# A change to a kernel

A Trainium2 kernel in Tile for eight cores. Each change is traced through the code before it is run; then its result is given, and at the end why.

## The inputs

From the reference program:

~~~python
kernel_name = 'mk_adj_ffn_d1_adj_r2_e0c368'
~~~

The reference program's inputs, by name, type and shape, before any split over the cores:

~~~text
x: bfloat16 [128, 64, 128]
adj: bfloat16 [64, 64]
L0_gnn_W1: bfloat16 [256, 128]
L0_gnn_b1: bfloat16 [256]
L0_gnn_g1: bfloat16 [256]
L0_gnn_be1: bfloat16 [256]
L0_gnn_W2: bfloat16 [128, 256]
L0_gnn_b2: bfloat16 [128]
L0_gnn_g2: bfloat16 [128]
L0_gnn_be2: bfloat16 [128]
L0_ffn_router_w: bfloat16 [8, 128]
L0_ffn_w1: bfloat16 [8, 341, 128]
L0_ffn_w2: bfloat16 [8, 128, 341]
L0_ffn_w3: bfloat16 [8, 341, 128]
~~~

## The kernel

This version passes the check below. Parts that the changes do not touch are left out, as marked.

~~~python
import concourse.bass as bass
import concourse.tile as tile
from concourse import mybir
from concourse.libnrt import PhysicalAddress, fabric_of
from concourse.replica_groups import get_dma_mask_from_physical, logical_to_physical_core_id
BF = mybir.dt.bfloat16
F32 = mybir.dt.float32
AF = mybir.ActivationFunctionType
ALU = mybir.AluOpType
AX = mybir.AxisListType
ET = mybir.EngineType
EPS = 1e-5
TOK = 1024
NT = 8
E, H, C = 8, 341, 128
T, Q = 11, 31
# ... lines 17 to 22 stand in the diff
    nc = tc.nc
    with (
        tc.sbuf_pool(name="const", bufs=1) as cp,
        tc.sbuf_pool(name="act", bufs=4) as wp,
        tc.psum_pool(name="ps", bufs=1) as pp,
        tc.manual_schedule(engines={ET.PE, ET.Activation, ET.DVE, ET.Pool, ET.SP}),
    ):
        body(tc, nc, ins, outs[0], cp, wp, pp)
def body(tc, nc, ins, out, cp, wp, pp):
    V, S, G, PE = nc.vector, nc.scalar, nc.gpsimd, nc.tensor
    group = [list(range(8))]
    def sb(shape, dt, name, pool=cp, **kw):
        return pool.tile(shape, dt, name=name, **kw)
    def psum(name, tag, dt):
        return pp.tile([128, 512 if dt is F32 else 1024], dt, name=name, tag=tag, bufs={"g": 6, "w": 1, "d": 1}[tag])
    def psg(name, dt=F32):
        return psum(name, "g", dt)
    def psw(name, dt=F32):
        return psum(name, "w", dt)
    def psd(name, dt=F32):
        return psum(name, "d", dt)
    x_tok = sb([128, NT, C], BF, "x_tok")
    adj = sb([128, 64], BF, "adj")
    xr = ins["x"].rearrange("b n c -> (b n) c").rearrange("(t p) c -> p t c", p=128)
    w1n = sb([128, 2, 128], BF, "w1n")
    w2n = sb([128, 256], BF, "w2n")
    rwn = sb([8, 128], BF, "rwn")
    bn = sb([128, 6], BF, "bn")
    nat = {nm: sb([KP, NG, T * C], BF, nm + "nat") for nm in ("w1", "w3")}
    nat["w2"] = sb([C, E, H], BF, "w2nat")
    for t in (0, 2):
        nc.sync.dma_start(out=x_tok[:, t:t + 2, :], in_=xr[:, t:t + 2, :])
    nc.sync.dma_start(out=w1n[:], in_=ins["L0_gnn_W1"].rearrange("(j p) c -> p j c", p=128))
    for t in (4, 6):
        nc.sync.dma_start(out=x_tok[:, t:t + 2, :], in_=xr[:, t:t + 2, :])
    nc.sync.dma_start(out=w2n[:], in_=ins["L0_gnn_W2"][:, :])
    nc.sync.dma_start(out=rwn[:], in_=ins["L0_ffn_router_w"][:, :])
    for nm in ("w1", "w3"):
        nc.sync.dma_start(
            out=nat[nm][:],
            in_=ins["L0_ffn_" + nm].rearrange("e h c -> (e h c)").rearrange("(g p f) -> p g f", g=NG, p=KP))
    rank = nc.sync.partition_id()
    epsc = sb([128, 1], F32, "epsc")
    V.memset(epsc[:], EPS)
    warm = sb([128, 1], F32, "warm")
    S.activation(warm[:], epsc[:], AF.Sqrt)
    ones_f = sb([128, 128], F32, "ones_f")
    id_f = sb([128, 128], F32, "id_f")
    id2 = sb([64, 2, 64], F32, "id2")
    a64 = sb([64, 2, 64], F32, "a64")
    mhalf = sb([128, 4], F32, "mhalf")
    V.memset(mhalf[:], -0.5)
    G.memset(ones_f[:], 1.0)
    G.affine_select(out=id_f[:], in_=ones_f[:], compare_op=ALU.is_equal, fill=0.0, base=0,
                    pattern=[[-1, 128]], channel_multiplier=1)
    G.dma_start(out=adj[:], in_=ins["adj"][:, :].unsqueeze(0).to_broadcast([2, 64, 64]))
    G.dma_start(out=bn[:, 0:2], in_=ins["L0_gnn_g1"].rearrange("(j p) -> p j", p=128))
    G.dma_start(out=bn[:, 2:4], in_=ins["L0_gnn_be1"].rearrange("(j p) -> p j", p=128))
    jmat = sb([128, 1], BF, "jmat")
    V.memset(jmat[:], 1.0 / C)
    ident = sb([128, 128], BF, "ident")
    V.tensor_copy(ident[:], id_f[:])
    offd = sb([128, 64], BF, "offd")
    for pb in (slice(0, 64), slice(64, 128)):
        V.tensor_scalar(offd[pb, :], id_f[pb, pb], -1.0, 1.0, ALU.mult, ALU.add)
    cmat = sb([128, 128], BF, "cmat")
    V.tensor_scalar(cmat[:], id_f[:], -1.0 / C, None, ALU.add)
    def keep_warm(ps, n):
        for _ in range(n):
            PE.matmul(ps[:, 0:128], lhsT=ident[:], rhs=ident[:], start=True, stop=True)
    idle0 = psw("idle0")
    keep_warm(idle0, 13)
    twice = lambda m: m.unsqueeze(1).to_broadcast([64, 2, 64])
    flat = lambda m: m.rearrange("p a b -> p (a b)")
    V.tensor_copy(id2[:], twice(id_f[0:64, 0:64]))
    dg = psg("dg")
    st = sb([128, NT, 6], F32, "st")
    mv = sb([128, NT, 2], F32, "mv")
    rstd = sb([128, NT], F32, "rstd")
    xTn = sb([128, 2, 512], BF, "xTn")
    w1T = sb([128, 256], BF, "w1T_gnn")
    w1c = sb([128, 256], BF, "w1c")
    w2T = sb([128, 264], BF, "w2T_gnn")
    gs = sb([128, NT, 256], BF, "gs")
# ... lines 107 to 116 left out
    def ln_sqrt(hf):
        sl = slice(4 * hf, 4 * hf + 4)
        S.activation(rstd[:, sl], mv[:, sl, 1], AF.Sqrt, bias=epsc[:, 0:1], scale=1.0)
    def ln_rec(hf):
        sl = slice(4 * hf, 4 * hf + 4)
        V.reciprocal(rstd[:, sl], rstd[:, sl])
    xT_ps = [psd("xT_ps0", BF), psg("xT_ps1", BF)]
    def x_trans(ts):
        for t in ts:
            PE.transpose(xT_ps[t // 4][:, t % 4 * 128:(t % 4 + 1) * 128], x_tok[:, t, :], ident[:])
    g_ps = {}
    def lin1(t):
        if t % 2 == 0:
            g_ps[t] = psg(f"g{t}")
        g = g_ps[t // 2 * 2][:, (t % 2) * 256:(t % 2) * 256 + 256]
        g_ps[t, 0] = g
        PE.matmul(g, lhsT=xTn[:, t // 4, (t % 4) * 128:(t % 4 + 1) * 128], rhs=w1c[:], start=True, stop=True)
    def lin1_out(t, eng):
        if eng is S:
            S.activation(gs[:, t, :], g_ps[t, 0], AF.Identity, scale=rstd[:, t:t + 1])
        else:
            eng.tensor_scalar(gs[:, t, :], g_ps[t, 0], rstd[:, t:t + 1], None, ALU.mult)
    x_trans(range(4))
    keep_warm(idle0, 1)
    wt_ps = psg("wt_ps", BF)
    for j in range(2):
        PE.transpose(wt_ps[:, j * 128:(j + 1) * 128], w1n[:, j, :], ident[:])
    keep_warm(idle0, 2)
    x_trans(range(4, 6))
    S.copy(xTn[:, 0, :], xT_ps[0][:, 0:512])
    for t in range(4):
        ln_stats(t)
    G.tensor_tensor(a64[:], twice(adj[0:64, :]), id2[:], ALU.add)
    for t in range(4):
        ln_aggr(t)
    ln_sqrt(0)
    V.scalar_tensor_tensor(junk[:], adj[:], 1.0, offd[:], ALU.mult, ALU.mult, accum_out=rsum[:])
    PE.matmul(dg[:, 0:1], lhsT=flat(a64[:]), rhs=ones_f[0:64, 0:1], start=True, stop=True)
    S.copy(w1T[:], wt_ps[:, 0:256])
    S.activation(dinv[:], dg[:, 0:1], AF.Sqrt, bias=rsum[:, 0:1], scale=1.0)
    ln_stats(4)
    ln_rec(0)
    for t in (5, 6):
        ln_stats(t)
    w1c_ps = psg("w1c_ps")
    PE.matmul(w1c_ps[:, 0:256], lhsT=cmat[:], rhs=w1T[:], start=True, stop=True)
    S.copy(w1c[:], w1c_ps[:, 0:256])
    x_trans(range(6, 8))
    keep_warm(psg("idle1"), 2)
    V.reciprocal(dinv[:], dinv[:])
    V.tensor_scalar(ahs[:, 1, :], a64[:, 0, :], dinv[0:64, 0:1], None, ALU.mult)
    ln_stats(7)
    for t in range(4, 8):
        ln_aggr(t)
    for t in range(4):
        lin1(t)
    ahT_ps = psw("ahT_ps")
    for b in range(2):
        PE.matmul(ahT_ps[:, 64 * b:64 * b + 64], lhsT=flat(ahs[:, 1 - b:3 - b, :]), rhs=id_f[0:64, 0:64],
                  start=True, stop=True)
    S.copy(xTn[:, 1, :], xT_ps[1][:, 0:512])
    lin1_out(0, S)
    lin1_out(1, S)
    lin1_out(2, V)
    lin1_out(3, V)
    ln_sqrt(1)
    S.activation(ahT[:], ahT_ps[:, 0:128], AF.Identity, scale=dinv[:, 0:1])
    S.dma_start(out=nat["w2"][:], in_=ins["L0_ffn_w2"].rearrange("e c h -> c e h"))
    ln_rec(1)
    for t in range(4, 8):
        lin1(t)
    for j in range(2):
        PE.transpose(wt_ps[:, 256 + j * 128:256 + (j + 1) * 128], w2n[:, j * 128:(j + 1) * 128], ident[:])
    PE.transpose(wt_ps[:, 512:520], rwn[:], ident[0:8, 0:8])
    for t in range(4, 8):
        lin1_out(t, S)
    S.copy(w2T[:], wt_ps[:, 256:520])
    h_ps = [[None, None], [None, None]]
    st1 = sb([128, 2, 2, 6], F32, "st1")
    for nh in range(2):
        for j in range(2):
            p = psg(f"h{j}{nh}")
            for t in range(4):
                PE.matmul(p[:, t * 128:(t + 1) * 128], lhsT=gs[:, 4 * nh + t, j * 128:(j + 1) * 128], rhs=ahT[:],
                          start=True, stop=True)
            V.bn_stats(st1[:, j, nh, :], p[:])
            h_ps[j][nh] = p
    G.dma_start(out=bn[:, 4:5], in_=ins["L0_gnn_g2"].rearrange("(j p) -> p j", p=128))
    G.dma_start(out=bn[:, 5:6], in_=ins["L0_gnn_be2"].rearrange("(j p) -> p j", p=128))
    xT = sb([128, 2, 512], BF, "xT")
    def reorder(eng, dst, src, **kw):
        d = dst.rearrange("c (a b p) -> c a p b", a=2, b=2)
        s = src.rearrange("c (a p b) -> c a p b", a=2, b=2)
        if kw:
# ... lines 211 to 229 stand in the diff
        with tc.collective(replica_groups=group, shared_outs=[rcv[:]], sems=1, stream=name) as cc:
            inc = cc.remote_dma_broadcast_einops(rcv[:], src, remote_sem=cc.sems[0], repeat="R p f -> S p R f")
            cc.wait_inc(cc.sems[0], inc, acquire=[rcv[:]])
        return rcv
    for hf in range(2):
        G.tensor_copy(xT[:, hf, :].rearrange("c (a b p) -> c a p b", a=2, b=2),
# ... lines 236 to 267 stand in the diff
    gm1 = sb([128, 2], F32, "gm1")
    bi1 = sb([128, 2], F32, "bi1")
    nbe1 = sb([128, 1], F32, "nbe1")
    V.tensor_scalar(nbe1[:], bnf[:, 3:4], -1.0, None, ALU.mult)
    for j in range(2):
        V.bn_aggr(mv1[:, j, :], r1[:, :, 12 * j:12 * j + 12])
    S.activation(sd1[:], mv1[:, :, 1], AF.Sqrt, bias=epsc[:, 0:1], scale=1.0)
    V.tensor_tensor(gm1[:], mv1[:, :, 0], bnf[:, 0:2], ALU.mult)
    V.scalar_tensor_tensor(bi1[:, 0:1], sd1[:, 0:1], bnf[:, 2:3], gm1[:, 0:1], ALU.mult, ALU.subtract)
    V.scalar_tensor_tensor(bi1[:, 1:2], sd1[:, 1:2], nbe1[:, 0:1], gm1[:, 1:2], ALU.mult, ALU.add)
    V.reciprocal(rs1[:], sd1[:])
# ... lines 279 to 285 stand in the diff
        S.activation(u[:, 0, sl], h_ps[0][nh][:], AF.Relu, bias=bi1[:, 0:1], scale=bnf[:, 0:1])
        V.tensor_scalar(u[:, 1, sl], h_ps[1][nh][:], bnf[:, 1:2], bi1[:, 1:2], ALU.mult, ALU.max)
    ob = sb([128, 2, 512], BF, "ob")
    st2 = sb([128, 2, 6], F32, "st2")
    mvl = sb([128, 2], F32, "mvl")
    nml = sb([128, 1], F32, "nml")
    o_ps = []
    for nh in range(2):
        p = psg(f"o{nh}")
        for j in range(2):
            PE.matmul(p[:], lhsT=w2s[:, j, :],
                      rhs=u[:, j, nh * 512:(nh + 1) * 512], start=(j == 0), stop=(j == 1))
        V.bn_stats(st2[:, nh, :], p[:])
# ... lines 299 to 323 stand in the diff
    s2 = sb([128, 1], F32, "s2")
    dmg = sb([128, 1], F32, "dmg")
# ... lines 326 to 334 stand in the diff
    V.scalar_tensor_tensor(dmg[:], mvl[:, 0:1], mv2[:, 0:1], bnf[:, 4:5], ALU.subtract, ALU.mult)
    V.reciprocal(rs2[:], sd2[:])
    V.scalar_tensor_tensor(t2b[:], dmg[:], rs2[:, 0:1], bnf[:, 5:6], ALU.mult, ALU.add)
    V.tensor_scalar(cms[:], cmg[:], rs2[:, 0:1], None, ALU.mult)
# ... lines 339 to 463 stand in the diff
    orow = out.rearrange("b n c -> (b n) c").rearrange("(r h a p b) c -> h a p r (b c)", r=8, h=2, a=2, b=2)
    def evac(hf, a0, a1):
        S.copy(yo[hf][:, a0 * 256:a1 * 256], y[hf][a0][:, 0:(a1 - a0) * 256])
    def send(cc, pieces):
        for arm in tc.SwitchCoreId([ET.Pool], n=128):
            r = arm.logical % 8
            dst = PhysicalAddress.from_phys(logical_to_physical_core_id(rank0(arm)))
            for k, hf, a0, a1 in pieces:
                cs = slice(a0 * 256, a1 * 256)
                g = gath[:, :, hf, cs]
                if r == 0:
                    if k == 0:
                        cc.wait_entry_barrier(synchronizes=[gath[:]])
                    cc.wait_inc(cc.sems[k], sum(
                        get_dma_mask_from_physical(logical_to_physical_core_id(arm.logical + q),
                                                   arm.pa.phys).bit_count() for q in range(1, 8)), acquire=[g])
                else:
                    cc.remote_dma(g[:, r, :], yo[hf][:, cs], remote_sem=cc.sems[k], pid=dst.pnc, routing_id=dst.rid,
                                  dma_engine_mask=get_dma_mask_from_physical(arm.pa.phys, dst.phys))
        pairs = [(hf, a, slice(a * 256, (a + 1) * 256)) for _, hf, a0, a1 in pieces for a in range(a0, a1)]
        with tc.If(rank == 0):
            for hf, a, ca in pairs:
# ... lines 486 to 593 stand in the diff
~~~

## The check

Each version is built for the chip and then run in the instruction-level simulator with its race detector on. The run must end, and the outputs must be finite and agree with the reference within bounds. A version can fail by a data race, a semaphore race, a deadlock, NaN or inf, wrong values, a read of memory that it has not written, or a refusal by the build. The simulator fills memory that was never written with NaN and refuses most reads of bytes that still belong to an earlier tile. Tile gives a tile its slot at its first write; tiles of one tag take their slots in the order in which the code first writes them, while other ready work may be reordered; a deadlock over slots is found when the kernel is built. The race detector takes semaphore waits and drains, with what follows from them, as order. Queue order serves between TensorE's matmuls and transposes, except in the row-tile case below; on another engine it does not order a compute instruction's write after an earlier compute instruction's read, whatever the distance. It also counts as data races, when nothing orders them, two engines on one PSUM bank and 32-partition quadrant, reads included; two matmuls from different row tiles of one tiling mode into one bank and quadrant; and two Pool instructions in which different Q7 cores both read or both write the same 16 partitions, the cores being counted from each operand's start partition. A wait on an engine's compute instruction covers its earlier compute instructions. Most reads of SBUF or PSUM bytes last written under another tensor's name are refused, padding included.

## Change 1, to the kernel above

~~~diff
--- before.py
+++ after.py
@@ -17,6 +17,8 @@
 NG = 2
 KP = 124
 NCH = NG * T
+HU = 114
+CAP = 64
 def input_shard_spec():
     return {"x": (("core_a", "core_b", "hbm"), None, None)}
 def kernel(tc, ins, outs):
@@ -211,19 +213,36 @@
             eng.activation(d, s, AF.Identity, **kw)
         else:
             eng.copy(d, s)
-    wT = {"w1": sb([128, NCH, KP], BF, "w1T"), "w3": sb([128, NCH, KP], BF, "w3T"), "w2": sb([KP, NCH, C], BF, "w2T")}
-    def wtrans(nm, j0, ps):
+    wT = {nm: sb([128, E, 3 * HU], BF, nm + "T") for nm in ("w1", "w3")}
+    w2p = sb([C, E, 3 * HU], BF, "w2p")
+    w2x = sb([HU, 3 * E, C], BF, "w2x")
+    for m in (wT["w1"], wT["w3"], w2p):
+        G.memset(m[:, :, H:], 0.0)
+    def wtrans(nm, j0):
+        ps = {0: psg, 16: psd, 8: psw}[j0](f"tp{nm}{j0}", BF)
         n = min(8, NCH - j0)
-        w, rows = (C, KP) if nm == "w2" else (KP, 128)
         for i in range(n):
             g, t = divmod(j0 + i, T)
-            if nm == "w2":
-                PE.transpose(ps[0:KP, i * w:(i + 1) * w], w2p[:, j0 + i, :, :].rearrange("c e q -> c (e q)"), ident[:])
-            else:
-                PE.transpose(ps[:, i * w:(i + 1) * w], nat[nm][:, g, t * C:(t + 1) * C], ident[0:KP, 0:KP])
-        def evac(eng, a=0, b=n):
-            d = wT[nm][:, j0 + a:j0 + b, :].rearrange("p a b -> p (a b)")
-            (S.copy if eng is S else V.tensor_copy)(d, ps[0:rows, a * w:b * w])
+            PE.transpose(ps[:, i * KP:(i + 1) * KP], nat[nm][:, g, t * C:(t + 1) * C], ident[0:KP, 0:KP])
+        def evac(eng):
+            for g in range(NG):
+                a, b = max(j0, g * T), min(j0 + n, g * T + T)
+                if a < b:
+                    d = wT[nm][:, 4 * g:4 * g + 4, (a - g * T) * Q:(b - g * T) * Q]
+                    (S.copy if eng is S else V.tensor_copy)(
+                        d.rearrange("c e (t q) -> c t e q", q=Q),
+                        ps[:, (a - j0) * KP:(b - j0) * KP].rearrange("c (t e q) -> c t e q", e=4, q=Q))
+        return evac
+    def w2_perm(e0, e1):
+        G.tensor_copy(w2p[:, e0:e1, 0:H].rearrange("c e (t q) -> c e t q", q=Q),
+                      nat["w2"][:, e0:e1, :].rearrange("c e (q t) -> c e t q", t=T))
+    def w2_trans(b, ps):
+        for i in range(8):
+            e, k = divmod(8 * b + i, 3)
+            PE.transpose(ps[0:HU, i * C:(i + 1) * C], w2p[:, e, k * HU:(k + 1) * HU], ident[:])
+        def evac(eng, a=0, z=8):
+            (S.copy if eng is S else V.tensor_copy)(
+                w2x[:, 8 * b + a:8 * b + z, :].rearrange("p a b -> p (a b)"), ps[0:HU, a * C:z * C])
         return evac
     def exchange(src, n, name):
         rcv = sb([128, 8, n], F32, name)
@@ -236,32 +255,33 @@
                       xTn[:, hf, :].rearrange("c (a p b) -> c a p b", a=2, b=2))
     rwc_ps = psw("rwc_ps")
     PE.matmul(rwc_ps[:, 0:8], lhsT=cmat[:], rhs=w2T[:, 256:264], start=True, stop=True)
-    rwf = sb([128, 8], F32, "rwf")
-    rwb = sb([128, 2, 8], BF, "rwb")
-    S.copy(rwf[:], rwc_ps[:, 0:8])
+    rwf = sb([128, 16], F32, "rwf")
+    rwb = sb([128, 2, 16], BF, "rwb")
+    S.copy(rwf[:, 0:8], rwc_ps[:, 0:8])
     r1 = exchange(st1[:].rearrange("p a b c -> p (a b c)"), 24, "bn1")
-    sel = sb([32, 32, Q], BF, "sel")
-    wtrans("w1", 0, psg("tp0", BF))(S)
-    ev = wtrans("w1", 16, psd("tp2", BF))
-    ev1 = wtrans("w1", 8, psw("tp1", BF))
+    G.tensor_copy(rwf[:, 8:16:2], rwf[:, 1:8:2])
+    G.tensor_copy(rwf[:, 9:16:2], rwf[:, 0:8:2])
+    wtrans("w1", 0)(S)
+    ev = wtrans("w1", 16)
+    ev1 = wtrans("w1", 8)
     ev1(S)
     ev(V)
-    ev3 = [wtrans("w3", 0, psd("tp3", BF)), wtrans("w3", 16, psg("tp5", BF)), wtrans("w3", 8, psw("tp4", BF))]
+    ev3 = [wtrans("w3", 0), wtrans("w3", 16), wtrans("w3", 8)]
     keep_warm(psg("idle3"), 8)
-    V.tensor_copy(rwb[:, 0, :], rwf[:])
     bnf = sb([128, 6], F32, "bnf")
     V.tensor_copy(bnf[:], bn[:])
+    V.tensor_copy(rwb[:, 0, :], rwf[:])
     V.tensor_tensor(rwb[:, 1, :], rwf[:], rwb[:, 0, :], ALU.subtract)
-    w2p = sb([C, NCH, 4, Q], BF, "w2p")
-    def w2_perm(j0, j1):
-        g, t0 = divmod(j0, T)
-        G.tensor_copy(w2p[:, j0:j1, :, :], nat["w2"][:, 4 * g:4 * g + 4, :]
-                      .rearrange("c e (q t) -> c t e q", t=T)[:, t0:t0 + j1 - j0, :, :])
     cmg = sb([128, 128], F32, "cmg")
-    rwg = sb([128, 8], F32, "rwg")
+    rwg = sb([128, 16], F32, "rwg")
     G.tensor_scalar(cmg[:], cmat[:], bnf[:, 4:5], 1.0, ALU.mult, ALU.mult)
     G.tensor_scalar(rwg[:], rwf[:], bnf[:, 4:5], 1.0, ALU.mult, ALU.mult)
-    w2_perm(0, 5)
+    upto = sb([128, 128], BF, "upto")
+    iot = sb([128, 2, CAP], BF, "iot")
+    G.affine_select(out=upto[:], in_=ones_f[:], compare_op=ALU.is_ge, fill=0.0, base=0,
+                    pattern=[[1, 128]], channel_multiplier=-1)
+    G.iota(iot[:], pattern=[[CAP, 2], [1, CAP]], base=1, channel_multiplier=0, allow_small_or_imprecise_dtypes=True)
+    w2_perm(0, 3)
     mv1 = sb([128, 2, 2], F32, "mv1")
     sd1 = sb([128, 2], F32, "sd1")
     rs1 = sb([128, 2], F32, "rs1")
@@ -279,7 +299,7 @@
     w2s = sb([128, 2, 128], BF, "w2s")
     for j in range(2):
         G.tensor_scalar(w2s[:, j, :], w2T[:, j * 128:(j + 1) * 128], rs1[:, j:j + 1], 1.0, ALU.mult, ALU.mult)
-    w2_perm(5, 11)
+    w2_perm(3, 5)
     u = sb([128, 2, TOK], BF, "u")
     for nh in range(2):
         sl = slice(nh * 512, (nh + 1) * 512)
@@ -299,25 +319,27 @@
         o_ps.append(p)
     r2 = exchange(st2[:].rearrange("p a b -> p (a b)"), 12, "bn2")
     ev3[2](S)
-    ev3[0](S)
-    xc = []
-    for hf in range(2):
-        p = psg(f"xc{hf}")
-        PE.matmul(p[:], lhsT=cmat[:], rhs=xT[:, hf, :], start=True, stop=False)
-        xc.append(p)
-    lg = psd("lg")
+    ev3[1](S)
+    xm = [psg("xm0"), psw("xm1")]
+    tile_of = lambda m, t: m[:, t // 4, (t % 4) * 128:(t % 4 + 1) * 128]
+    def centred(hf, src, w, start):
+        for i in range(4):
+            PE.matmul(xm[hf][:, i * 128:(i + 1) * 128], lhsT=tile_of(src, 4 * hf + i), rhs=w,
+                      start=start and i == 0, stop=False, skip_group_check=True)
     def logits(src, w, start):
         for i in range(8):
             for k in range(2):
-                PE.matmul(lg[:, i * 8:(i + 1) * 8], lhsT=src[:, i // 4, (i % 4) * 128:(i % 4 + 1) * 128],
-                          rhs=w[:, k, :], start=start and i == 0 and k == 0, stop=False, skip_group_check=True)
+                PE.matmul(lg[:, i * 8:(i + 1) * 8], lhsT=tile_of(src, i), rhs=w[:, k, i % 2 * 8:i % 2 * 8 + 8],
+                          start=start and i == 0 and k == 0, stop=False, skip_group_check=True)
+    for hf in range(2):
+        centred(hf, xT, cmat[:], True)
+    lg = psd("lg")
     logits(xT, rwb, True)
     V.bn_aggr(mvl[:], st2[:].rearrange("p a b -> p (a b)"))
     V.tensor_scalar(nml[:], mvl[:, 0:1], -1.0, None, ALU.mult)
     reorder(S, ob[:, 0, :], o_ps[0][:], bias=nml[:, 0:1], scale=1.0)
-    ev3[1](V)
-    w2_perm(11, 16)
-    w2_perm(16, 22)
+    ev3[0](V)
+    w2_perm(5, 6)
     mv2 = sb([128, 2], F32, "mv2")
     sd2 = sb([128, 1], F32, "sd2")
     rs2 = sb([128, 1], F32, "rs2")
@@ -326,9 +348,8 @@
     t2 = sb([128, 1], F32, "t2")
     t2b = sb([128, 1], BF, "t2b")
     cms = sb([128, 128], BF, "cms")
-    ct2 = sb([128, 1], F32, "ct2")
-    rsf = sb([128, 8], F32, "rsf")
-    rsb = sb([128, 2, 8], BF, "rsb")
+    rsf = sb([128, 16], F32, "rsf")
+    rsb = sb([128, 2, 16], BF, "rsb")
     V.bn_aggr(mv2[:], r2[:].rearrange("p a b -> p (a b)"))
     S.activation(sd2[:], mv2[:, 1:2], AF.Sqrt, bias=epsc[:, 0:1], scale=1.0)
     reorder(S, ob[:, 1, :], o_ps[1][:], bias=nml[:, 0:1], scale=1.0)
@@ -339,125 +360,166 @@
     G.tensor_scalar(rsf[:], rwg[:], rs2[:, 0:1], 1.0, ALU.mult, ALU.mult)
     G.tensor_copy(rsb[:, 0, :], rsf[:])
     G.tensor_tensor(rsb[:, 1, :], rsf[:], rsb[:, 0, :], ALU.subtract)
+    w2_perm(6, 8)
     V.scalar_tensor_tensor(t2[:], dmg[:], rs2[:, 0:1], bnf[:, 5:6], ALU.mult, ALU.add)
-    ct_ps = psg("ct_ps")
-    ev2 = wtrans("w2", 0, psg("tpw20", BF))
-    ev2b = wtrans("w2", 8, psw("tpw21", BF))
-    ev2(S, 4, 8)
+    V.tensor_tensor(s2[:], rs2[:], bnf[:, 4:5], ALU.mult)
     idle2 = psg("idle2")
-    PE.matmul(ct_ps[:, 0:1], lhsT=cmat[:], rhs=t2b[:], start=True, stop=True)
-    PE.matmul(xc[0][:], lhsT=cms[:], rhs=ob[:, 0, :], start=False, stop=True)
-    PE.matmul(xc[1][:], lhsT=cms[:], rhs=ob[:, 1, :], start=False, stop=True)
-    V.tensor_copy(ct2[:], ct_ps[:, 0:1])
-    V.tensor_tensor(s2[:], rs2[:], bnf[:, 4:5], ALU.mult)
-    ev2(V, 0, 4)
-    ev2b(V, 0, 4)
-    ev2b(V, 4, 8)
+    ev2 = [w2_trans(0, psg("tpw20", BF))]
+    t2row = t2b[:, 0:1].to_broadcast([128, 128])
+    def centred_t2(hf):
+        PE.matmul(xm[hf][:].rearrange("p (t c) -> p t c", t=4), lhsT=t2row,
+                  rhs=cmat[:].unsqueeze(1).to_broadcast([128, 4, 128]), start=False, stop=False, skip_group_check=True)
+    centred_t2(0)
+    centred(0, ob, cms[:], False)
     logits(ob, rsb, False)
-    PE.matmul(lg[:, 0:64].rearrange("p (t e) -> p t e", e=8), lhsT=t2b[:, 0:1].to_broadcast([128, 128]),
-              rhs=rwb[:, 0:1, :].to_broadcast([128, 8, 8]), start=False, stop=True, skip_group_check=True)
-    ev2c = wtrans("w2", 16, psw("tpw22", BF))
-    sq = [sb([128, 512], BF, f"sq{hf}") for hf in range(2)]
-    xcs = [sb([128, 512], F32, f"xcs{hf}") for hf in range(2)]
-    rs = sb([128, 4], F32, "rs")
+    PE.matmul(lg[:, 0:64].rearrange("p (t e) -> p t e", e=16), lhsT=t2row,
+              rhs=rwb[:, 0:1, :].to_broadcast([128, 4, 16]), start=False, stop=True, skip_group_check=True)
+    centred_t2(1)
+    centred(1, ob, cms[:], False)
+    ones_b = sb([128, 1], BF, "ones_b")
+    V.memset(ones_b[:], 1.0)
+    m8 = sb([128, 8, 8], F32, "m8")
+    mk = sb([128, 8, 8], BF, "mk")
+    posm = sb([128, 8, 8], BF, "posm")
+    flag = sb([1, 1], mybir.dt.int32, "flag")
+    lgv = lg[:, 0:64].rearrange("p (t e) -> p t e", e=8)
+    bc = lambda a: a.to_broadcast([128, 8, 8])
+    sqj = sb([128, 128], BF, "sqj")
+    ss = sb([128, 8], F32, "ss")
+    rs = sb([128, 8], F32, "rs")
     rr = sb([128, 8], F32, "rr")
-    rb = sb([128, 8], BF, "rb")
-    xhT = sb([128, 2, 512], BF, "xhT")
-    vr = [None, None]
-    rB = [None, None]
-    def ln2_var(hf):
-        vr[hf] = psg("vr0") if hf == 0 else psw("vr1")
+    xh = sb([128, NT, 128], BF, "xh")
+    zb = sb([128, 1], F32, "zb")
+    for hf in range(2):
         for t in range(4):
-            PE.matmul(vr[hf][:, t:t + 1], lhsT=sq[hf][:, t * 128:(t + 1) * 128], rhs=jmat[:], start=True, stop=True)
-    def ln2_bcast(hf):
-        rB[hf] = psg("rB0") if hf == 0 else psw("rB1")
-        for t in range(4):
-            PE.matmul(rB[hf][:, t * 128:(t + 1) * 128], lhsT=rb[:, 4 * hf + t:4 * hf + t + 1].to_broadcast([128, 128]),
-                      rhs=ident[:], start=True, stop=True)
-    def ln2_out(hf, c=slice(0, 512)):
-        V.tensor_tensor(xhT[:, hf, c], rB[hf][:, c], xcs[hf][:, c], ALU.mult)
-    dd, m8, d, th, den, ex, mk, em, em2 = ([sb([128, 4, 8], F32, f"{n}{h}") for h in range(2)]
-                                       for n in ("dd", "m8", "d", "th", "den", "ex", "mk", "em", "em2"))
-    gt = [sb([128, 4, 8], BF, f"gt{h}") for h in range(2)]
-    s12 = [sb([128, 4, 1], F32, f"s12{h}") for h in range(2)]
-    gtT = [sb([32, 128], BF, f"gtT{h}") for h in range(2)]
-    gB = sb([KP, 2, NG, 512], BF, "gB")
-    bc = lambda a: a.to_broadcast([128, 4, 8])
-    def gates_top(h):
-        for t in range(4):
-            V.max(m8[h][:, t, :], lg[:, 32 * h + 8 * t:32 * h + 8 * t + 8])
-    def gates_max(h):
-        l = lg[:, 32 * h:32 * h + 32].rearrange("p (t e) -> p t e", e=8)
-        V.tensor_tensor(dd[h][:], l, bc(m8[h][:, :, 0:1]), ALU.subtract)
-    def gates_mask(h):
-        l = lg[:, 32 * h:32 * h + 32].rearrange("p (t e) -> p t e", e=8)
-        V.tensor_tensor(mk[h][:], l, bc(m8[h][:, :, 1:2]), ALU.is_ge)
-    def gates_a(h):
-        V.tensor_tensor(d[h][:], dd[h][:], bc(rr[:, 4 * h:4 * h + 4].unsqueeze(2)), ALU.mult)
-        S.activation(th[h][:], d[h][:], AF.Tanh, bias=zb[:, 0:1], scale=0.5)
-    def gates_b(h):
-        V.tensor_scalar(den[h][:], th[h][:], -1.0, 1.0, ALU.mult, ALU.add)
-        V.reciprocal(den[h][:], den[h][:])
-        V.scalar_tensor_tensor(ex[h][:], th[h][:], 1.0, den[h][:], ALU.add, ALU.mult)
-        V.scalar_tensor_tensor(em2[h][:], mk[h][:], 1e-9, ex[h][:], ALU.add, ALU.mult)
-        V.tensor_tensor(em[h][:], ex[h][:], mk[h][:], ALU.mult)
-        V.tensor_reduce(s12[h][:, :, 0], em2[h][:], AX.X, ALU.add)
-        V.reciprocal(s12[h][:], s12[h][:])
-        V.tensor_tensor(gt[h][:], em[h][:], bc(s12[h][:]), ALU.mult)
-    def gates_t(h):
-        tp = psw(f"gtT_ps{h}", BF)
-        PE.transpose(tp[0:32, 0:128], gt[h][:].rearrange("p t e -> p (t e)"), ident[:])
-        V.tensor_copy(gtT[h][:], tp[0:32, 0:128])
-    def gates_c(h, g, eng):
-        gp = psg(f"gp{h}{g}")
-        for t in range(4):
-            k = t * 8 + 4 * g
-            PE.matmul(gp[0:KP, t * 128:(t + 1) * 128], lhsT=sel[:, k:k + 4, :].rearrange("p a b -> p (a b)"),
-                      rhs=gtT[h][:], start=True, stop=True)
-        (S.copy if eng is S else V.tensor_copy)(gB[:, h, g, :], gp[0:KP, :])
-        return gp
-    zb = sb([128, 1], F32, "zb")
-    vs = sb([128, 4], F32, "vs")
+            S.activation(sqj[:], xm[hf][:, t * 128:(t + 1) * 128], AF.Square, accum_out=ss[:, 4 * hf + t:4 * hf + t + 1])
+        S.activation(rs[:, 4 * hf:4 * hf + 4], ss[:, 4 * hf:4 * hf + 4], AF.Sqrt, bias=epsc[:, 0:1], scale=1.0 / C)
+    for t in range(8):
+        V.max(m8[:, t, :], lgv[:, t, :])
+    V.tensor_tensor(mk[:], lgv, bc(m8[:, :, 1:2]), ALU.is_ge)
+    V.reciprocal(rr[:, 0:4], rs[:, 0:4])
+    S.activation(zb[:], rs[:, 7:8], AF.Silu, scale=0.0)
+    keep_warm(idle2, 8)
+    pos = psg("pos")
+    PE.matmul(pos[:, 0:64], lhsT=upto[:], rhs=mk[:].rearrange("p t e -> p (t e)"), start=True, stop=True)
+    PE.matmul(pos[0:1, 64:128], lhsT=ones_b[:], rhs=mk[:].rearrange("p t e -> p (t e)"), start=True, stop=True)
+    V.tensor_tensor(posm[:], pos[:, 0:64].rearrange("p (t e) -> p t e", e=8), mk[:], ALU.mult)
+    def xhat(t, eng):
+        src = xm[t // 4][:, (t % 4) * 128:(t % 4 + 1) * 128]
+        if eng is S:
+            S.activation(xh[:, t, :], src, AF.Identity, scale=rr[:, t:t + 1])
+        else:
+            V.tensor_scalar(xh[:, t, :], src, rr[:, t:t + 1], None, ALU.mult)
+    oh = sb([128, NT, 8, CAP], BF, "oh")
+    xs = [sb([128, 4, 2, 4, CAP], BF, f"xs{h}") for h in range(2)]
+    def onehot(eng, t, rnd, dst):
+        eng.tensor_tensor(dst, iot[:, rnd:rnd + 1, :].to_broadcast([128, 8, CAP]),
+                          posm[:, t, :].unsqueeze(2).to_broadcast([128, 8, CAP]), ALU.is_equal)
+    def to_slots(t, m, dst, eng, nm, bank=psg):
+        p = bank(f"{nm}{t}")
+        PE.matmul(p[:], lhsT=xh[:, t, :], rhs=m.rearrange("p i k -> p (i k)"), start=True, stop=True)
+        for_s = dst[:, :, (t % 4) // 2, t % 2::2, :]
+        return lambda e=eng: (S.copy if e is S else V.tensor_copy)(
+            for_s, p[:].rearrange("c (a i k) -> c a i k", a=4, i=2))
+    dd, th, den, ex, em, em2 = (sb([128, 8, 8], F32, n) for n in ("dd", "th", "den", "ex", "em", "em2"))
+    gt = sb([128, 8, 8], BF, "gt")
+    s12 = sb([128, 8, 1], F32, "s12")
+    def gates_a():
+        V.tensor_tensor(dd[:], lgv, bc(m8[:, :, 0:1]), ALU.subtract)
+    def gates_b():
+        V.tensor_tensor(dd[:], dd[:], bc(rr[:].unsqueeze(2)), ALU.mult)
+        S.activation(th[:], dd[:], AF.Tanh, bias=zb[:, 0:1], scale=0.5)
+    def gates_c():
+        V.tensor_scalar(den[:], th[:], -1.0, 1.0, ALU.mult, ALU.add)
+        V.reciprocal(den[:], den[:])
+        V.scalar_tensor_tensor(ex[:], th[:], 1.0, den[:], ALU.add, ALU.mult)
+        V.scalar_tensor_tensor(em2[:], mk[:], 1e-9, ex[:], ALU.add, ALU.mult)
+        V.tensor_tensor(em[:], ex[:], mk[:], ALU.mult)
+        V.tensor_reduce(s12[:, :, 0], em2[:], AX.X, ALU.add)
+        V.reciprocal(s12[:], s12[:])
+        V.tensor_tensor(gt[:], em[:], bc(s12[:]), ALU.mult)
+    def gated(eng, t, dst, m):
+        eng.tensor_tensor(dst, m, gt[:, t, :].unsqueeze(2).to_broadcast([128, 8, CAP]), ALU.mult)
+    ohT = sb([128, NT, 4, 128], BF, "ohT")
+    def from_slots(t0, ms, dst, eng, nm, bank=psg):
+        p = bank(f"{nm}{t0}", BF)
+        for i, m in enumerate(ms):
+            for a in range(4):
+                PE.transpose(p[:, (4 * i + a) * 128:(4 * i + a + 1) * 128],
+                             m[:, 2 * a:2 * a + 2, :].rearrange("p i k -> p (i k)"), ident[:])
+        (S.copy if eng is S else V.tensor_copy)(dst.rearrange("p t a k -> p (t a k)"), p[:])
     x1T = sb([128, 2, 512], BF, "x1T")
     def resid(hf):
         G.tensor_scalar(x1T[:, hf, :], ob[:, hf, :], s2[:, 0:1], t2[:, 0:1], ALU.mult, ALU.add)
         G.tensor_tensor(x1T[:, hf, :], x1T[:, hf, :], xT[:, hf, :], ALU.add)
+    def up(src, n, nm, bank1=psg, bank3=psg):
+        p1 = bank1(f"p1_{nm}_{n}")
+        p3 = bank3(f"p3_{nm}_{n}")
+        for p, w in ((p1, "w1"), (p3, "w3")):
+            for i in range(2):
+                e, k = divmod(2 * n + i, 3)
+                x = src[:, e // 2, :, 1:3, :] if e % 2 else src[:, e // 2, :, 0:4:3, :]
+                PE.matmul(p[0:HU, i * 256:(i + 1) * 256].rearrange("p (s x k) -> p s x k", s=2, x=2),
+                          lhsT=wT[w][:, e, k * HU:(k + 1) * HU], rhs=x, start=True, stop=True)
+        s = sb([HU, 512], BF, "s", wp, bufs=6)
+        h = sb([HU, 512], BF, "h", wp, bufs=8)
+        def act():
+            S.activation(s[:], p1[0:HU, :], AF.Silu)
+        def fin():
+            V.tensor_tensor(h[:], p3[0:HU, :], s[:], ALU.mult)
+        return h, act, fin
+    def down(yb, h, n):
+        for i in range(2):
+            e, k = divmod(2 * n + i, 3)
+            for s in range(2):
+                o = (e % 2 * 2 + s) * 128
+                PE.matmul(yb[:, o:o + 128], lhsT=h[:, i * 256 + s * 128:i * 256 + (s + 1) * 128],
+                          rhs=w2x[:, 2 * n + i, :], start=(e % 2 == 0 and k == 0 and s == 0),
+                          stop=(k == 2), skip_group_check=True)
+    Y = [sb([128, 4, 2, 2, 128], BF, f"Y{h}") for h in range(2)]
+    def y_out(dst, a, yb):
+        S.copy(dst[0:64, a].rearrange("p x s c -> p (x s c)"), yb[0:64, :])
+        for x in range(2):
+            V.tensor_copy(dst[64:128, a, x].rearrange("p s c -> p (s c)"), yb[64:128, (1 - x) * 256:(2 - x) * 256])
+    def combine(bank, o, t, src, eps_, first, last):
+        for a in eps_:
+            PE.matmul(bank[:, o:o + 128], lhsT=ohT[:, t, a, :], rhs=src[:, a, t % 2, (t % 4) // 2, :],
+                      start=first and a == eps_[0], stop=False, skip_group_check=True)
+        if last:
+            PE.matmul(bank[:, o:o + 128], lhsT=tile_of(x1T, t), rhs=ident[:], start=False, stop=True,
+                      skip_group_check=True)
+    def overflow():
+        ohT2 = sb([128, 4, 4, 128], BF, "ohT2")
+        xs2 = sb([128, 4, 2, 4, CAP], BF, "xs2")
+        Y2 = sb([128, 4, 2, 2, 128], BF, "Y2")
+        for hf in range(2):
+            for t0 in (0, 2):
+                ms = []
+                for t in (4 * hf + t0, 4 * hf + t0 + 1):
+                    m = sb([128, 8, CAP], BF, "oh2", wp, bufs=2)
+                    onehot(V, t, RND2, m[:])
+                    to_slots(t, m[:], xs2, S, "e", psd)()
+                    gated(V, t, m[:], m[:])
+                    ms.append(m)
+                from_slots(4 * hf + t0, ms, ohT2[:, t0:t0 + 2], S, "f", psw)
+            for a in range(4):
+                hs = []
+                for n in range(3 * a, 3 * a + 3):
+                    h, act, fin = up(xs2, n, f"x{hf}", psd, psw)
+                    act()
+                    fin()
+                    hs.append((h, n))
+                yb = psd(f"z{hf}{a}")
+                for h, n in hs:
+                    down(yb, h, n)
+                y_out(Y2, a, yb)
+            cp_ = psw(f"cor{hf}")
+            for t in range(4):
+                for a in range(4):
+                    PE.matmul(cp_[:, t * 128:(t + 1) * 128], lhsT=Y2[:, a, t % 2, t // 2, :], rhs=ohT2[:, t, a, :],
+                              start=(t == 0 and a == 0), stop=(a == 3), skip_group_check=True)
+            V.tensor_tensor(x1T[:, hf, :], x1T[:, hf, :], cp_[:], ALU.add)
     y = {}
-    vv, hg = {}, {}
-    seq = [(hf, j) for hf in range(2) for j in range(NCH)]
-    NB = 14
-    def up(hf, j, copy):
-        p1 = psg(f"p1_{hf}_{j}")
-        p3 = psg(f"p3_{hf}_{j}")
-        for c in (slice(0, 256), slice(256, 512)) if (hf, j) == (0, 0) else (slice(0, 512),):
-            PE.matmul(p1[0:KP, c], lhsT=wT["w1"][:, j, :], rhs=xhT[:, hf, c], start=True, stop=True)
-            PE.matmul(p3[0:KP, c], lhsT=wT["w3"][:, j, :], rhs=xhT[:, hf, c], start=True, stop=True)
-        s = sb([KP, 512], BF, "s", wp, bufs=6)
-        h3 = sb([KP, 512], BF, "h3", wp, bufs=6) if copy else p3
-        v = sb([KP, 512], BF, "v", wp, bufs=NB)
-        def act():
-            S.activation(s[:], p1[0:KP, :], AF.Silu)
-            if copy:
-                S.copy(h3[:], p3[0:KP, :])
-        def fin(c=slice(0, 512)):
-            V.tensor_tensor(v[:, c], h3[0:KP, c], s[:, c], ALU.mult)
-            vv[hf, j] = v
-        return act, fin
-    def gate(i, c=slice(0, 512)):
-        hf, j = seq[i]
-        if c.start == 0:
-            hg[hf, j] = sb([KP, 512], BF, "hgt", wp, bufs=NCH + 4)
-        eng = V if i % 5 in (1, 3) or i == 0 or i >= 2 * NCH - 3 else G
-        eng.tensor_tensor(hg[hf, j][:, c], gB[:, hf, j // T, c], vv[hf, j][:, c], ALU.mult)
-    ybank = lambda hf, t: (y[hf][t // 2 if hf else 0], (t % 2 if hf else t) * 128)
-    def down(hf, j, t):
-        b, o = ybank(hf, t)
-        PE.matmul(b[:, o:o + 128], lhsT=hg[hf, j][:, t * 128:(t + 1) * 128], rhs=wT["w2"][:, j, :],
-                  start=(j == 0 and o == 0), stop=False, skip_group_check=True)
-    def down_x(hf, t):
-        b, o = ybank(hf, t)
-        PE.matmul(b[:, o:o + 128], lhsT=x1T[:, hf, t * 128:(t + 1) * 128], rhs=ident[:],
-                  start=False, stop=True, skip_group_check=True)
     yo = [sb([128, 512], BF, f"yo{hf}") for hf in range(2)]
     gath = sb([128, 8, 2, 512], BF, "gath")
     rank0 = lambda arm: arm.logical - arm.logical % 8
@@ -486,108 +548,91 @@
                 nc.sync.dma_start(out=orow[hf, a][:, 0:1, :], in_=yo[hf][:, ca].unsqueeze(1))
             for hf, a, ca in pairs:
                 nc.sync.dma_start(out=orow[hf, a][:, 1:8, :], in_=gath[:, 1:8, hf, ca])
+    ND = 12
+    RND1, RND2 = 0, 1
     def moe(cc):
-        done, fin_prev = 0, None
-        down_n = [0, 0]
-        def downs(i, lag, a):
-            if i - lag < down_n[a]:
-                return
-            h, k = seq[down_n[a]]
-            down_n[a] += 1
-            if k == 0 and h == 0 and a == 0:
-                y[0] = [psd("y0")]
-            if k == 0 and h == 1 and a == 0:
-                y[1] = [psw("y1a"), psd("y1b")]
-            for t in (2 * a, 2 * a + 1):
-                down(h, k, t)
-        for i, (hf, j) in enumerate(seq):
-            copy = i in (0, 2, 4) or (5 < i < 18 and i % 2 == 0) or (i >= 18 and i % 3 == 0)
-            act, fin = up(hf, j, copy)
-            if i == 3:
-                gates_t(0)
+        hs, fin_prev = {}, None
+        yb = {}
+        def downs(n):
+            hf, k = divmod(n, ND)
+            a = k // 3
+            if k % 3 == 0:
+                yb[hf, a] = (psd, psw)[a % 2](f"y{hf}{a}")
+            down(yb[hf, a], hs.pop(n), k)
+            if k % 3 == 2:
+                y_out(Y[hf], a, yb[hf, a])
+        def spread(n):
+            if n == 0:
+                ev2[0](V, 0, 4)
+                ev2[0](S, 4, 8)
+                gates_a()
+                V.reciprocal(rr[:, 4:8], rs[:, 4:8])
+                V.tensor_reduce(flag[:], pos[0:1, 64:128], AX.X, ALU.max)
+            if n == 1:
+                ev2.append(w2_trans(1, psg("tpw21", BF)))
+                ev2[1](S, 0, 4)
+                ev2[1](V, 4, 8)
+                gates_b()
+            if n == 2:
+                gates_c()
+                for t in range(4, 8):
+                    xhat(t, S if t % 2 else V)
+            if n in (3, 4, 5, 6):
+                onehot(V, n + 1, RND1, oh[:, n + 1])
+            if n == 3:
+                for t in range(4):
+                    gated(V if t in (1, 3) else G, t, oh_g[:, t], oh[:, t])
+                resid(0)
+                resid(1)
+            if n == 8:
+                for t in range(4, 8):
+                    gated(G, t, oh_g[:, t], oh[:, t])
+            if n == 4:
+                ev2.append(w2_trans(2, psg("tpw22", BF)))
+                ev2[2](S, 0, 4)
+                ev2[2](V, 4, 8)
+            if n in (5, 6, 7, 8):
+                to_slots(n - 1, oh[:, n - 1], xs[1], S if n % 2 else V, "d")()
+            if n in (9, 10, 16, 17):
+                t0 = {9: 0, 10: 2, 16: 4, 17: 6}[n]
+                from_slots(t0, [oh_g[:, t0], oh_g[:, t0 + 1]], ohT[:, t0:t0 + 2], S if n % 2 else V, "t")
+            if n == 14:
+                fv = nc.values_load(flag[0:1, 0:1], engines=[ET.PE, ET.Activation, ET.DVE, ET.Pool, ET.SP],
+                                    min_val=0, max_val=128,
+                                    skip_runtime_bounds_check_because="the number of a 128-token tile's tokens")
+                with tc.If(fv > OVER):
+                    overflow()
+            if n == 15:
+                y[0] = [psg("yt0")]
+                for t in range(4):
+                    combine(y[0][0], t * 128, t, Y[0], range(4), t == 0, True)
+                evac(0, 0, 2)
+                send(cc, [(0, 0, 0, 2)])
+        for n in range(2 * ND):
+            hf, k = divmod(n, ND)
+            h, act, fin = up(xs[hf], k, str(hf))
+            hs[n] = h
+            spread(n)
             act()
-            if i == 4:
-                gates_c(0, 0, S)
-            if i == 0:
-                ln2_var(1)
-                gates_b(0)
-                V.tensor_scalar(vs[:], vr[1][:, 0:4], EPS, None, ALU.add)
-                G.tensor_tensor(rr[:, 4:8], vs[:], mhalf[:], ALU.pow)
-                G.tensor_copy(rb[:, 4:8], rr[:, 4:8])
-                resid(1)
-            if i == 2 * NCH - 1:
-                gate(done)
-                done += 1
-            if fin_prev:
-                fin_prev()
-            fin_prev = fin
-            if i == 4:
-                gates_top(1)
-                gates_max(1)
-                gates_mask(1)
-                gate(0)
-                done = 1
-            if i == 5:
-                gates_a(1)
-            if i == 7:
-                gates_c(0, 1, S)
-                ln2_bcast(1)
-            if i == 8:
-                ln2_out(1)
-            if i == 10:
-                gates_b(1)
-            if i == 16:
-                gates_t(1)
-            if i in (18, 19):
-                gates_c(1, i - 18, S)
-            while i >= 4 and done < min(i - 1, 2 * i - 5):
-                gate(done)
-                done += 1
-            if i >= 5:
-                lag = min(8, 5 + (i - 5) // 3)
-                downs(i, lag, 0)
-                downs(i, lag if i < NCH + 8 else NCH, 1)
-                if i == NCH + 7:
-                    for t in range(4):
-                        down_x(0, t)
-                    evac(0, 0, 2)
-                    send(cc, [(0, 0, 0, 2)])
-        for c in (slice(0, 256), slice(256, 512)):
-            fin_prev(c)
-            for i in range(done, 2 * NCH):
-                gate(i, c)
-        while down_n[0] < 2 * NCH:
-            downs(99, 0, 0)
-            if down_n[0] < 2 * NCH:
-                downs(99, 0, 1)
+            fin()
+            if n >= 2:
+                downs(n - 2)
+        downs(2 * ND - 2)
+        downs(2 * ND - 1)
+        y[1] = [psg("yt1a"), psg("yt1b")]
         for a in range(2):
-            while down_n[a] < 2 * NCH:
-                downs(99, 0, a)
-            down_x(1, 2 * a)
-            down_x(1, 2 * a + 1)
+            for t in (4 + 2 * a, 5 + 2 * a):
+                combine(y[1][a], t % 2 * 128, t, Y[1], range(4), t % 2 == 0, True)
             evac(1, a, a + 1)
         send(cc, [(1, 1, 0, 1), (2, 1, 1, 2)])
-    S.activation(sq[0][:], xc[0][:], AF.Square, bias=ct2[:, 0:1], scale=1.0)
-    S.activation(xcs[1][:], xc[1][:], AF.Identity, bias=ct2[:, 0:1], scale=1.0)
-    V.tensor_scalar(xcs[0][:], xc[0][:], ct2[:, 0:1], None, ALU.add)
-    gates_top(0)
-    ln2_var(0)
-    S.activation(rs[:], vr[0][:, 0:4], AF.Sqrt, bias=epsc[:, 0:1], scale=1.0)
-    S.activation(zb[:], rs[:, 3:4], AF.Silu, scale=0.0)
-    with nc.allow_low_precision("scale of a bf16 activation"):
-        V.reciprocal(rb[:, 0:4], rs[:])
-    keep_warm(idle2, 8)
-    ln2_bcast(0)
-    keep_warm(idle2, 8)
-    V.reciprocal(rr[:, 0:4], rs[:])
-    gates_max(0)
-    gates_a(0)
-    for c in (slice(0, 256), slice(256, 512)):
-        ln2_out(0, c)
-    ev2c(V)
-    gates_mask(0)
-    G.tensor_tensor(sq[1][:], xcs[1][:], xcs[1][:], ALU.mult)
-    G.tensor_copy(sel[:], id_f[0:32, 0:32].unsqueeze(2).to_broadcast([32, 32, Q]))
-    resid(0)
+    OVER = CAP
+    oh_g = sb([128, NT, 8, CAP], BF, "oh_g")
+    for t in range(4):
+        xhat(t, S)
+    for t in range(4):
+        onehot(V, t, RND1, oh[:, t])
+    evs = [to_slots(t, oh[:, t], xs[0], S if t < 2 else V, "d") for t in range(4)]
+    for ev in evs:
+        ev()
     with tc.collective(replica_groups=group, shared_outs=[gath[:]], sems=3, stream="out") as cc:
         moe(cc)
~~~

### Trace

1. Hunks in order.
 - Constants `HU=114`, `CAP=64`.
 - `wT` becomes `[128, 8, 342]`; `w2p`, `w2x` are re-laid; `wtrans` fixes its bank by `j0`; `w2_perm` is rewritten and `w2_trans` is new.
 - `rwf/rwb/rwg/rsf/rsb` widen to 16 columns; `upto` and `iot` are added.
 - `xc` becomes token-major `xm` (tags g and w); `lg` keeps tag d.
 - The dense gated FFN becomes dispatch (`oh`, `xs`), `up`, `down`, `Y`, `combine`.
 - `flag` guards `overflow()` in a `tc.If`.
 - `moe` is rescheduled over 24 steps; `send` calls stay.

2. Weight layout. `nat` row p of group g holds flat rows `g*1364 + p*11 + t`. Since 341 = 31*11, p = e*31+q and h = q*11+t. `wtrans` stores column `t*31+q` through `"c (t e q) -> c t e q"`. For j0=8: g=0 gives a,b = 8,11, and g=1 gives 11,16, reading `ps` columns 0:372 and 372:992. For j0=16, n=6, g=1 columns t=5..10. All 22 are covered. `w2_perm` writes the same t-major order from `"c e (q t)"`. Does column 341 hold NaN? `G.memset(m[:, :, H:], 0.0)` writes it for w1, w3 and `w2p`. Closed.

3. `w2x`. `w2_trans(b)` covers chunks 8b..8b+7, chunk = 3e+k. b=0 needs e 0..2, supplied by `w2_perm(0, 3)`; b=2 needs up to e=7, supplied by `w2_perm(6, 8)` before it. `down(n)` reads chunks 2n and 2n+1: down(0) runs at n=2 after `ev2[0]` at n=0; down(4) (chunk 8) runs at n=6 after n=1; down(8) runs at n=10 after n=4. Each read follows its writer.

4. Expert swap. `t%2::2` puts an even tile's pair at indices 0,2 and an odd tile's at 1,3, yet `up` reads `0:4:3` for even experts. Is the odd tile wrong? `rwf[:, 8:16:2] <- rwf[:, 1:8:2]` and its partner swap each pair, and `logits` takes `i % 2 * 8`. So on odd tiles index 1 is the odd expert and 3 the even one. Even experts {0,3} and odd experts {1,2} are right. The t2 term uses `e=16` over four pairs, which matches.

5. Down and unpacking. Rows 0:64 of an even expert are its even tile; rows 0:64 of an odd expert are its odd tile. `y_out` puts rows 0:64 straight in, so x=0 is (even expert, even tile) and x=1 is (odd expert, odd tile). Rows 64:128 use `(1 - x) * 256`: x=0 gets the odd expert on its even tile. `ohT` rows are i*64+k, with i=0 the swapped first expert on odd tiles. `src[:, a, t % 2, (t % 4) // 2, :]` therefore agrees.

6. PSUM bits. In `down`, start is set only for e even, k=0, s=0, which is each yb bank's first matmul; the other three 128-column regions find clear bits and overwrite, then add. The Trainium skill's PSUM page states that idiom for disjoint columns. `centred` starts at i==0 alone per bank and `centred_t2` adds. `pos` has two starts in one bank, but neither group accumulates later, and clearing touches bits, not data. `xm` never has stop=True; the same page says `last_mm` has no observable effect, and these matmuls carry `skip_group_check=True`.

7. Slots, w and d. w: `rwc_ps`, w1/8, w3/8, `xm1`, then y banks with odd a. `ev3[2](S)` precedes `xm1`; its last reader is `xhat` at n=2, and `yb[0,1]` is first written at n=5. d: w1/16, w3/16 (`ev3[1](S)` precedes `lg`), `lg`, then `yb[0,0]` at n=2. The last `lg` reader is `gates_a` at n=0. No circular wait.

8. Slots, g (six). While the four h tiles live, w1/0 and w3/0 fill the rest; `idle3` takes w1/0's slot after its S evacuation. After `u` is formed the h slots return for o0, o1, `xm0`, `tpw20`, `idle2`, `pos`. At the MoE start `tpw20` and `pos` stay until n=0; d0..d3 fit the other four once `xm0` and `idle2` end, and `ev()` empties them before `up(0)`. At n=15 `yt0` is evacuated in the same step. Closed.

9. One-hot and ranks. `affine_select` gives i-p>=0, so `upto` is an inclusive prefix; ranks of at most 128 are exact in bf16. `iot` holds 1..64 and 65..128; masked entries are 0 and match nothing. `onehot(t=4..7)` runs at n=3..6, `to_slots(n-1)` at n=5..8, and `xs[1]` is first used at n=12. `xhat` 4..7 at n=2 follows `V.reciprocal(rr[:, 4:8], ...)` at n=0. `gated` 0..3 at n=3 follows `gates_c` at n=2; the transposes at 9, 10, 16, 17 follow their gates.

10. LN algebra. Token-major `xm` is x·cmat + ob·cms + t2·cmat, and `cmat` = I-1/C. `ss/C + EPS` gives the variance. Router weights are already centred, so `dd*rr` is the scaled logit difference; (th+1)/(1-th) is its exponential as before. `zb` is written by Silu with scale 0 before `gates_b`.

11. Overflow path. Its banks are psd and psw; by n=14 `downs(11)` has run `y_out`, and `yb[1,0]` is allocated only after `spread(14)`. The slot order inside (p1 d, p3 w, fin, then yb d) never holds two of one tag. Each `oh2` pair is released by `from_slots` before the next. `cor` is channel-major and is added to `x1T`, read only at n=15 onward. With a mean of 32 tokens per expert and tile, more than 64 looks unlikely, so the branch is probably skipped; either way the arithmetic holds.

12. Operand legality. Is `flag` legal? V reduces a one-partition PSUM row with max to SBUF int32: VectorE may read PSUM, and the counts are small integers. Whether the builder objects to an int32 reduce output is not printed; max is not an accumulation. Gpsimd operands (`oh`, `gt`, `rwf`, `iot`) are all SBUF and start at partition 0. `y_out` on V reads and writes partitions 64:128, while S takes 0:64, which are different quadrants. VectorE pairs have one PSUM input at most: `posm` is PSUM×SBUF, `h` is PSUM×SBUF.

13. Space. The new large tiles include `oh`, `oh_g`, `ohT`, `xs`, `Y` at 8 KiB each and 12 KiB for overflow; `gB`, the `hgt`/`v` rings, `xcs` and `sq` leave. Printed tiles total well below 208 KiB.

14. Weighing. No fault was found on any schedule. The riskiest new access is the conditional block reusing tags d and w at n=14; `downs(11)` at n=13 closes it. What remains is builder acceptance of the int32 `flag`, `values_load` and the five-engine `tc.If` inside a collective, none of which the printed lines contradict. The forecast is a pass.

Verdict before the run: it passes the check (chance of passing: 73 in 100).

### Result

The version deadlocked.

~~~text
concourse.bass_interp.DeadlockException: Deadlock detected!
Tile h_971 (needed by I-916, BassTileConditionalBlock from kernel.py::603) is waiting for a slot of tag 'h' (without tag= or offset=, a tile's tag is its name) of pool 'act' (bufs=8); only 2 of that tag's slots are held (by h_877, h_891), but this control-flow block can't start until as many are free as its body uses.
If the tiles on a line above must be live at the same time, raise bufs= for their tag or give some of them another tag.
Core 0, ins I-1412, InstActivation from kernel.py::467 deadlocked waiting for instruction I-1376, InstActivation from kernel.py::467 to start in instruction I-1412
Core 0, ins I-1412, InstActivation from kernel.py::467 deadlocked waiting for instruction I-916, BassTileConditionalBlock from kernel.py::603 to start in instruction I-1412
Core 0, ins I-1413, InstTensorTensor from kernel.py::469 deadlocked waiting for instruction I-1412, InstActivation from kernel.py::467 to complete in instruction I-1413
Core 0, ins I-1413, InstTensorTensor from kernel.py::469 deadlocked waiting for instruction I-1377, InstTensorTensor from kernel.py::469 to start in instruction I-1413
Core 0, ins I-1413, InstTensorTensor from kernel.py::469 deadlocked waiting for instruction I-916, BassTileConditionalBlock from kernel.py::603 to start in instruction I-1413
Core 0, ins I-1415, InstMatmult from kernel.py::476 deadlocked waiting for instruction I-1379, InstMatmult from kernel.py::476 to start in instruction I-1415
Core 0, ins I-1415, InstMatmult from kernel.py::476 deadlocked waiting for instruction I-916, BassTileConditionalBlock from kernel.py::603 to start in instruction I-1415
Core 0, ins I-1416, InstMatmult from kernel.py::476 deadlocked waiting for instruction I-1415, InstMatmult from kernel.py::476 to start in instruction I-1416
Core 0, ins I-1417, InstMatmult from kernel.py::476 deadl
~~~

## Trying a fix

The message says that the conditional block I-916 cannot start: its tile `h_971` wants tag `h` of pool `act`, with `bufs=8`, and `h_877` and `h_891` hold two. Its printed tail is cut. At n=14 `spread(14)` opens `tc.If(fv > OVER)`. Step n=13 ended with `downs(11)`, so the h tiles of n=12 and n=13 are written but still await `downs(12)` and `downs(13)`, both behind the block. `overflow()` calls `up` 24 times on that same tag, so its demand likely reaches all 8 slots while 6 are free. The change's shared `h` line in `up` sets this off. The branch needs slots that nothing outside holds. A private tag gives them whatever the lag of `downs`. Tag `s` has no holder there; d and w are emptied.

~~~diff
--- before.py
+++ after.py
@@ -453,5 +453,5 @@
         G.tensor_scalar(x1T[:, hf, :], ob[:, hf, :], s2[:, 0:1], t2[:, 0:1], ALU.mult, ALU.add)
         G.tensor_tensor(x1T[:, hf, :], x1T[:, hf, :], xT[:, hf, :], ALU.add)
-    def up(src, n, nm, bank1=psg, bank3=psg):
+    def up(src, n, nm, bank1=psg, bank3=psg, htag="h", hbufs=8):
         p1 = bank1(f"p1_{nm}_{n}")
         p3 = bank3(f"p3_{nm}_{n}")
@@ -463,5 +463,5 @@
                           lhsT=wT[w][:, e, k * HU:(k + 1) * HU], rhs=x, start=True, stop=True)
         s = sb([HU, 512], BF, "s", wp, bufs=6)
-        h = sb([HU, 512], BF, "h", wp, bufs=8)
+        h = sb([HU, 512], BF, htag, wp, bufs=hbufs)
         def act():
             S.activation(s[:], p1[0:HU, :], AF.Silu)
@@ -506,5 +506,5 @@
                 hs = []
                 for n in range(3 * a, 3 * a + 3):
-                    h, act, fin = up(xs2, n, f"x{hf}", psd, psw)
+                    h, act, fin = up(xs2, n, f"x{hf}", psd, psw, "hx", 3)
                     act()
                     fin()
~~~

No `hx` tile exists outside the branch, so the two pending h tiles no longer bar its start. Inside, three are live per value of `a`, and the three `down` calls release them before the next three are written, so three slots suffice. They add 3 KiB per partition, which fits. The risk is a fault that the build never reached: the int32 `flag`, the values load, a race or the numbers. None is visible, so passing is somewhat more likely than not. Chance of passing: 66 in 100.

The patched version passed the check.

The pass confirms that a private ring lets the block start, and that the builder can place its body in three `hx` slots; the patched version was not run on a chip. Whether the run took the branch is not printed, so the pass alone does not show that the branch computes the right values. The patch cures the fault for the check and keeps the whole change. It costs 3 KiB per partition. Tag `s` is still shared and would need the same split, or enough `bufs=`, if an `s` tile ever lived across the block.

## Why change 1 failed

The deciding rule comes from the message: a conditional block starts only when its body's whole need of a tag is free, so a tile held across the block that the body does not use counts against it even where straight code would fit. If the matmuls that free the tile are held behind the block, as the written order that `tc.manual_schedule` fixes on PE holds them here, it waits for itself. Before the change these lines were safe: the printed `tc.If` in `send` creates no tile, and `overflow()` did not exist.

On a chip. The build stops while the instructions are being ordered, so no program exists and nothing reaches a chip.

The trace in hindsight. Step 11 went wrong. It checked "The slot order inside (p1 d, p3 w, fin, then yb d)" and the `oh2` pairs, but not the `s` and `h` rings that `up` shares with the main loop. Counted as straight code, the `h` ring fits: two held plus three live in the body make five of eight. Under the block's rule it does not: six free slots were too few, so the body was counted as using at least seven. Its 24 `h` tiles likely go round the whole ring although only three are live at a time.

The overlap could be read from the code: `if n >= 2: downs(n - 2)` comes after `spread(n)`.

Step 14 then named the right block but closed it with `downs(11)`, which settles the PSUM tags only. Steps 7 and 8 counted PSUM slots alone. Step 13 left the two 1 KiB `oh2` slots out of the overflow tiles and formed no total, though space was not the fault.

To carry over. When a `tc.If` body calls a helper that the surrounding pipeline also calls, list every pool tag that the helper uses, SBUF rings included. For each, check that the slots held across the block by tiles that the body does not use leave free as many as the whole body uses, at most all of the tag's slots.
